# A change to a kernel

A Trainium2 kernel in Tile for eight cores. Each change is traced through the code before it is run; then its result is given, and at the end why.

## The inputs

From the reference program:

~~~python
kernel_name = 'mk_macaron_d1_jaxref_r4_28c420'
~~~

The reference program's inputs, by name, type and shape, before any split over the cores:

~~~text
L0_attn_x: bfloat16 [1, 4096, 256]
L0_attn_Wk: bfloat16 [256, 256]
L0_attn_Wq: bfloat16 [256, 256]
L0_attn_Wv: bfloat16 [256, 256]
L0_attn_Wo: bfloat16 [256, 256]
L0_attn_bo: bfloat16 [256]
L0_attn_kln_g: bfloat16 [16]
L0_attn_kln_b: bfloat16 [16]
L0_attn_qln_g: bfloat16 [16]
L0_attn_qln_b: bfloat16 [16]
L0_ffn_base_W: bfloat16 [256, 256]
L0_ffn_base_b: bfloat16 [256]
L0_ffn_shared_A: bfloat16 [16, 256]
L0_ffn_shared_B: bfloat16 [256, 16]
L0_ffn_routed_A: bfloat16 [6, 16, 256]
L0_ffn_routed_B: bfloat16 [6, 256, 16]
L0_ffn_router_W: bfloat16 [6, 256]
L0_ffn_router_b: bfloat16 [6]
~~~

## The kernel

This version passes the check below. Parts that the changes do not touch are left out, as marked.

~~~python
import concourse.bass as bass
import concourse.tile as tile
from concourse import mybir
F32 = mybir.dt.float32
F16 = mybir.dt.float16
BF16 = mybir.dt.bfloat16
I32 = mybir.dt.int32
U32 = mybir.dt.uint32
ALU = mybir.AluOpType
ACTF = mybir.ActivationFunctionType
AX = mybir.AxisListType
GROUP = [list(range(8))]
EPS = 1e-5
ONES2 = 1.0 + 16256.0 / 8388608.0
def input_shard_spec():
    return {}
def kernel(tc, ins, outs):
    nc = tc.nc
    out = outs[0]
    x = ins["L0_attn_x"]
    pid = nc.sync.partition_id()
    with (
# ... lines 23 to 26 left out
    ):
        MB = ps.tile([128, 512], F32, name="MB")
        ACC = ps.tile([128, 512], F32, name="ACC")
        def b16(bank):
            return bank.bitcast(BF16)
        x_in = cp.tile([128, 4, 256], BF16, name="x_in")
        xv = x.rearrange("o (g c p) d -> (o c) p g d", g=4, c=8)
        nc.sync.dma_start(out=x_in[:, 0:2, :], in_=xv[bass.ds(pid, 1), :, 0:2, :].rearrange("o p g d -> (o p) g d"))
        baseW = cp.tile([128, 2, 256], BF16, name="baseW")
        ext = cp.tile([128, 256], BF16, name="ext")
        nc.sync.dma_start(out=ext[0:96, :], in_=ins["L0_ffn_routed_A"].rearrange("e r i -> (e r) i"))
        bnat = cp.tile([128, 2, 113], BF16, name="bnat")
        ball = cp.tile([128, 256], BF16, name="ball")
        rb = cp.tile([128, 6], BF16, name="rb")
        wqkv = cp.tile([128, 3, 2, 256], BF16, name="wqkv")
        lnp = cp.tile([128, 4, 16], BF16, name="lnp")
        lncol = cp.tile([16, 4], BF16, name="lncol")
        wo = cp.tile([128, 2, 256], BF16, name="wo")
        bob = cp.tile([128, 256], BF16, name="bob")
# ... lines 46 to 55 left out
        for t, nm in enumerate(("L0_attn_Wq", "L0_attn_Wk", "L0_attn_Wv")):
            nc.sync.dma_start(out=wqkv[:, t, :, :], in_=ins[nm].rearrange("(c p) i -> p c i", p=128))
        for t, nm in enumerate(("L0_attn_qln_g", "L0_attn_qln_b", "L0_attn_kln_g", "L0_attn_kln_b")):
            nc.sync.dma_start(out=lnp[:, t, :], in_=ins[nm][:].partition_broadcast(128))
        for t, nm in enumerate(("L0_attn_qln_g", "L0_attn_qln_b", "L0_attn_kln_g", "L0_attn_kln_b")):
# ... lines 61 to 64 left out
        epsc = cp.tile([128, 1], F32, name="epsc")
        nc.vector.memset(epsc[:], EPS)
        tiny = cp.tile([128, 1], F32, name="tiny")
        nc.vector.memset(tiny[:], 1e-30)
        mhalf = cp.tile([128, 1], F32, name="mhalf")
        nc.vector.memset(mhalf[:], -0.5)
        ebase = cp.tile([128, 6], F32, name="ebase")
        nc.vector.memset(ebase[:], 2.718281828459045)
        hw = [cp.tile([128, 113], BF16, name=f"hw{i}") for i in range(4)]
        lgp = [cp.tile([128, 8], F32, name=f"lgp{i}") for i in range(4)]
        for i in range(4):
            nc.vector.memset(lgp[i][:, 6:8], -3.0e38)
        ident = cp.tile([128, 128], BF16, name="ident")
# ... lines 78 to 80 left out
        iota6 = cp.tile([128, 6], F32, name="iota6")
        nc.gpsimd.iota(iota6[:], pattern=[[1, 6]], base=0, channel_multiplier=0,
                       allow_small_or_imprecise_dtypes=True)
        perm = cp.tile([128, 2, 4, 16], BF16, name="perm")
# ... lines 85 to 87 left out
        cent = cp.tile([128, 2, 4, 16], BF16, name="cent")
# ... lines 89 to 94 left out
        vones = cp.tile([128, 4, 4, 8], BF16, name="vones")
# ... lines 96 to 103 left out
        sel = cp.tile([32, 4, 8, 16], BF16, name="sel")
# ... lines 105 to 107 left out
        tile16 = cp.tile([16, 8, 16], BF16, name="tile16")
# ... lines 109 to 111 left out
        rqk = [cp.tile([64, 8, 3, 128], BF16, name=f"rqk{i}") for i in range(4)]
        rqk2 = [cp.tile([128, 8, 2, 128], BF16, name=f"rqkb{i}") for i in range(4)]
        sqk = [cp.tile([128, 2, 3, 128], BF16, name=f"sqk{i}") for i in range(4)]
        vaug = [cp.tile([128, 8, 2, 32], BF16, name=f"vaug{i}") for i in range(4)]
        for i in range(4):
            nc.gpsimd.memset(rqk[i][:, :, 1:3, :].bitcast(F32), ONES2)
        wrhs = cp.tile([128, 2, 374], BF16, name="wrhs")
        def prep_base_pe():
            for oc in range(2):
                for ic in range(2):
                    nc.tensor.matmul(T[0][:, 256 * ic + 128 * oc:256 * ic + 128 * oc + 128],
                                     baseW[:, oc, 128 * ic:128 * ic + 128], ident[:], start=True, stop=True)
        def prep_ext_pe():
            for ic in range(2):
                nc.tensor.matmul(T[1][:, 118 * ic:118 * ic + 118], ext[0:118, 128 * ic:128 * ic + 128],
                                 ident[0:118, 0:118], start=True, stop=True)
        def prep_b_pe():
            for oc in range(2):
                nc.tensor.matmul(T[2][0:113, 128 * oc:128 * oc + 128], bnat[:, oc, :], ident[:],
                                 start=True, stop=True)
        serial = iter(range(1000))
        def small(shape, dt=F32):
            return cp.tile(shape, dt, name=f"small{next(serial)}")
        class Norm:
            def __init__(self, dst, src, use_act, std=None):
                self.d, self.s, self.act, self.std = dst, src, use_act, std
                self.lv, self.rs = small([128, 1]), small([128, 1])
                self.st, self.mv = small([128, 6]), small([128, 2])
            def stats(self):
                for step in self.steps().values():
                    step()
            def steps(self):
                v, a, p = nc.vector, nc.scalar, nc.gpsimd
                r = {"bn": lambda: v.bn_stats(self.st[:], self.s), "ag": lambda: v.bn_aggr(self.mv[:], self.st[:])}
                if self.std is not None:
                    r["sub"] = lambda: v.tensor_scalar(self.d, self.s, self.mv[:, 0:1], None, ALU.subtract)
                if self.act:
                    r["ln"] = lambda: a.activation(self.lv[:], self.mv[:, 1:2], ACTF.Ln, bias=epsc[:])
                    r["rs"] = lambda: a.activation(self.rs[:], self.lv[:], ACTF.Exp, scale=-0.5)
                    if self.std is not None:
                        r["sd"] = lambda: a.activation(self.std, self.lv[:], ACTF.Exp, scale=0.5)
                else:
                    r["ln"] = lambda: v.tensor_scalar(self.lv[:], self.mv[:, 1:2], EPS, None, ALU.add)
                    r["rs"] = lambda: p.tensor_tensor(self.rs[:], self.lv[:], mhalf[:], ALU.pow)
                    if self.std is not None:
                        r["sd"] = lambda: p.tensor_tensor(self.std, self.lv[:], self.rs[:], ALU.mult)
                return r
            def apply(self):
                nc.vector.tensor_scalar(self.d, self.s, self.mv[:, 0:1], self.rs[:], ALU.subtract, ALU.mult)
        class Gate:
            def __init__(self, i, pm, use_act, norm):
                self.norm = norm
                self.i, self.pm, self.act, self.lg = i, pm, use_act, lgp[i]
                self.mx, self.ix = small([128, 8]), small([128, 8], U32)
                self.ex, self.oh = small([128, 6]), small([128, 2, 6])
                self.nm, self.zz = small([128, 7]), small([128, 3])
            def select(self):
                for step in self.select_steps():
                    step()
            def weigh(self):
                for step in self.weigh_steps():
                    step()
# ... lines 174 to 179 left out
                def expo():
                    if self.act:
                        nc.scalar.activation(ex[:], ex[:], ACTF.Exp)
                    else:
                        nc.gpsimd.tensor_tensor(ex[:], ebase[:], ex[:], ALU.pow)
# ... lines 185 to 203 left out
        x1 = [cp.tile([128, 256], F32, name=f"x1_{g}") for g in range(4)]
        x1b = [cp.tile([128, 256], F32, name=f"x1b_{g}") for g in range(4)]
        x2T = [cp.tile([128, 2, 128], BF16, name=f"x2T_{i}") for i in range(4)]
        class Ffn:
            def __init__(self, g, src, dst, use_act, tag):
                self.g, self.src, self.dst, self.act = g, src, dst, use_act
                self.xh = cp.tile([128, 256], BF16, name=f"xh{tag}{g}")
                self.xhT = cp.tile([128, 2, 128], BF16, name=f"xhT{tag}{g}")
                self.hT = cp.tile([128, 128], BF16, name=f"hT{tag}{g}")
                self.part = cp.tile([128, 256], F32, name=f"part{tag}{g}")
            def norm(self):
                self.n = Norm(self.xh[:], self.src, self.act, hw[self.g][:, 112:113])
                return self.n
            def stats(self):
                self.norm().stats()
            def tr_in(self, banks, engs):
                transpose2(self.xh, self.xhT, banks, engs)
            def mm(self, pm, parts=((256, 374), (0, 256))):
                self.pm = pm
                for lo, hi in parts:
                    for ic in range(2):
                        nc.tensor.matmul(pm[:, lo:hi], self.xhT[:, ic, :], wrhs[:, ic, lo:hi],
                                         start=(ic == 0), stop=(ic == 1))
                if parts[0][0]:
                    self.gate = Gate(self.g, pm[:, 256:374], self.act, self.n)
            def partial(self):
                nc.vector.scalar_tensor_tensor(self.part[:], self.pm[:, 0:256], self.n.rs[:], self.src,
                                               ALU.mult, ALU.add)
            def tr_h(self, bank, eng):
                nc.tensor.transpose(bank[0:113, :], hw[self.g][:], ident[:])
                self.copy_h(bank, eng)
            def copy_h(self, bank, eng):
                eng(self.hT[0:113, :], bank[0:113, :])
            def lora(self, bank):
                own = bank is not None
                dst = bank if own else self.pm[:, 0:256]
                self.lora_mm(dst, own)
                self.finish(dst, own)
            def lora_mm(self, dst, own):
                nc.tensor.matmul(dst, self.hT[0:113, :], ball[0:113, :], start=own, stop=True, skip_group_check=not own)
            def finish(self, dst, own):
                nc.vector.scalar_tensor_tensor(self.dst, dst, self.n.rs[:], self.part[:] if own else self.src,
                                               ALU.mult, ALU.add)
        class Plan:
            def __init__(self):
                self.tasks, self.end = {}, {}
            def add(self, name, eng, dur, deps, fn, rank, at=0.0):
                self.tasks[name] = (eng, dur, deps, fn, rank, at)
            def run(self):
                free, left, emitted = {}, dict(self.tasks), []
                while left:
                    cands = []
                    for n, (eng, dur, deps, fn, rank, at) in left.items():
                        if all(d in self.end for d in deps):
                            t = max([at, free.get(eng, 0.0)] + [
                                self.end[d][0] + (0.19 if self.end[d][1] != eng else 0.0 if eng == "pe" else 0.13)
                                for d in deps])
                            cands.append((rank, t, n, eng, dur))
                    best = None
                    for eng in {c[3] for c in cands}:
                        mine = sorted(c for c in cands if c[3] == eng)
                        pick = mine[0]
                        for c in mine[1:]:
                            if c[1] + c[4] <= pick[1] + 0.03:
                                pick = c
                        if best is None or pick[1] < best[1]:
                            best = pick
                    rank, t, n, eng, dur = best
                    self.end[n] = (t + dur, eng)
                    free[eng] = t + dur
                    emitted.append((t, n))
                    del left[n]
                for t, n in sorted(emitted, key=lambda e: e[0]):
                    self.tasks[n][3]()
        def transpose2(src, dst, banks, engs, what=(1, 1)):
            for ic in range(2):
                if what[0]:
                    to = banks[ic] if len(banks) == 2 else banks[0][:, 128 * ic:128 * ic + 128]
                    nc.tensor.transpose(to[:, 0:128], src[:, 128 * ic:128 * ic + 128], ident[:])
            if not what[1]:
                return
            if len(banks) == 2:
                for ic in range(2):
                    engs[ic](dst[:, ic, :], banks[ic][:, 0:128])
            else:
                engs[0](dst[:], banks[0].rearrange("p (c k) -> p c k", c=2))
        wqT = cp.tile([128, 3, 2, 2, 2, 64], BF16, name="wqT")
        gb = cp.tile([128, 4], F32, name="gb")
        def prep_qkv_pe(t):
            bank = T[(1, 0, 2)[t]]
            rhs = cent if t < 2 else perm
            for kc in range(2):
                for ic in range(2):
                    nc.tensor.matmul(bank[:, 256 * ic + 128 * kc:256 * ic + 128 * kc + 128],
                                     wqkv[:, t, kc, 128 * ic:128 * ic + 128],
                                     rhs[:].rearrange("p h s d -> p (h s d)"), start=True, stop=True)
        def prep_qkv_copy(t, ic):
            bank = T[(1, 0, 2)[t]]
            srcv = bank[:, 256 * ic:256 * ic + 256].rearrange("p (k h s) -> p h k s", k=2, h=2)
            nc.scalar.copy(wqT[:, t, ic, :, :, :], srcv)
        def prep_gb_pe():
            nc.tensor.matmul(MB[:, 0:4], tile16[:].rearrange("p s d -> p (s d)"), lncol[:], start=True, stop=True)
        def prep_gb():
            nc.vector.tensor_scalar(gb[:], MB[:, 0:4], 0.25, None, ALU.mult)
        flag = cp.tile([1, 1], I32, name="flag")
        bt = cp.tile([128, 2, 2, 16], F32, name="bt")
        bs = cp.tile([128, 8], F32, name="bs")
        negu = cp.tile([128, 1], F32, name="negu")
        def bound_steps():
# ... lines 313 to 319 left out
            yield lambda: v.tensor_reduce(bs[:, 3:4], flat[:, 0, :], axis=AX.X, op=ALU.max,
                                          apply_absolute_value=True)
            def norms():
                v.tensor_reduce(bs[:, 1:3], flat[:, 1:3, :], axis=AX.X, op=ALU.add)
            def bound_roots():
                nc.scalar.activation(bs[:, 4:6], bs[:, 1:3], ACTF.Ln, bias=tiny[:])
                nc.scalar.activation(bs[:, 4:6], bs[:, 4:6], ACTF.Exp, scale=0.5)
# ... lines 327 to 332 left out
        def weave(*gens):
            gens = list(gens)
            while gens:
                for a in list(gens):
                    step = next(a, None)
                    if step is None:
                        gens.remove(a)
                    else:
                        step()
        def fill(i):
            nc.vector.tensor_scalar(rqk[i][:, :, 0, :], rqk[i][:, :, 1, :], negu[0:64, :], -1.0 / 256, ALU.mult,
                                    ALU.mult)
        class Qkv:
            def __init__(self, g, q, k, v, var, bc):
                self.g, self.b, self.var, self.bc = g, (q, k, v), var, bc
                self.sq = wp.tile([128, 2, 256], BF16, name="sq")
                self.lv = wp.tile([32, 128], F32, name="lv")
                self.rstd = wp.tile([32, 128], F16, name="rstd")
                self.qc = wp.tile([128, 2, 256], F32, name="qc")
            def mm(self, t):
                for h in range(2):
                    for ic in range(2):
                        nc.tensor.matmul(self.b[t][:, 128 * h:128 * h + 128],
                                         wqT[:, t, ic, h, :, :].rearrange("p k s -> p (k s)"), x2T[self.g][:, ic, :],
                                         start=(ic == 0), stop=(ic == 1))
            def sq_act(self, t):
                nc.scalar.activation(self.sq[:, t, :], self.b[t], ACTF.Square)
            def copy(self, t):
                nc.vector.tensor_copy(self.qc[:, t, :], self.b[t])
            def sq_dve(self, t):
                nc.vector.tensor_tensor(self.sq[:, t, :], self.qc[:, t, :], self.qc[:, t, :], ALU.mult)
            def copy_v(self, eng):
                eng(sqk[self.g][:, :, 2, :], self.b[2].rearrange("p (h n) -> p h n", h=2))
            def sum_sq(self, t, first=0):
                for h in range(2):
                    j = 2 * t + h
                    nc.tensor.matmul(self.var, vones[:, j, :, :].rearrange("p a b -> p (a b)"),
                                     self.sq[:, t, 128 * h:128 * h + 128], start=(t == first and h == 0), stop=(t != first and h == 1))
            def rs(self):
                nc.scalar.activation(self.lv[:], self.var, ACTF.Ln, bias=epsc[0:32, :])
                nc.scalar.activation(self.rstd[:], self.lv[:], ACTF.Exp, scale=-0.5)
            def spread(self, t):
                for h in range(2):
                    j = 2 * t + h
                    nc.tensor.matmul(self.bc[:, 128 * j:128 * j + 128], sel[:, j, :, :].rearrange("p s d -> p (s d)"),
                                     self.rstd[:], start=True, stop=True)
            def scale(self, t):
                nc.vector.scalar_tensor_tensor(sqk[self.g][:, :, t, :],
                                               self.qc[:, t, :].rearrange("p (h n) -> p h n", h=2),
                                               gb[:, 2 * t:2 * t + 1],
                                               self.bc[:, 256 * t:256 * t + 256].rearrange("p (h n) -> p h n", h=2),
                                               ALU.mult, ALU.mult)
            def shift(self, t, on_act):
                dst = sqk[self.g][:, :, t, :]
                if on_act:
                    nc.scalar.activation(dst, dst, ACTF.Identity, bias=gb[:, 2 * t + 1:2 * t + 2])
                else:
                    nc.vector.tensor_scalar(dst, dst, gb[:, 2 * t + 1:2 * t + 2], None, ALU.add)
        def exchange_qkv(g):
            with tc.collective(replica_groups=GROUP, shared_outs=[rqk[g][:]], sems=1, stream="main") as cc:
                (s0,) = cc.sems
                n0 = 0
                for h in range(2):
                    n0 += cc.remote_dma_broadcast_einops(
                        rqk[g][32 * h:32 * h + 16, :, :, :].rearrange("d r t n -> d r (t n)"),
                        sqk[g][:, h, :, :].rearrange("p t n -> p (t n)"),
                        remote_sem=s0, rearrange="R (S d) f -> S d R f", sizes={"S": 8})
                cc.wait_inc(s0, n0, acquire=[rqk[g][:]])
        def vprep(g, bank):
            V = b16(bank)[:, 0:512].rearrange("p (j d) -> p j d", j=8)
            for r in range(8):
                nc.tensor.transpose(V[:, r, :], rqk[g][:, r, 2, :], ident[0:64, 0:64])
            nc.vector.tensor_copy(vaug[g][:], V.rearrange("p j (h d) -> p j h d", h=2))
        def true_max(g, bank):
            band = cp.tile([128, 15 * 128], BF16, name=f"band{g}")
            nc.gpsimd.memset(band[:], 0.0)
            nc.gpsimd.affine_select(out=band[:], in_=band[:], pattern=[[-1, 15 * 128]], compare_op=ALU.is_ge,
                                    fill=-3.0e38, base=7 * 128, channel_multiplier=1)
            maxs = cp.tile([128, 2, 8], F32, name=f"maxs{g}")
            mx8 = cp.tile([128, 8], F32, name=f"mx8{g}")
            qh = cp.tile([64, 128], BF16, name=f"qh{g}")
            sm = cp.tile([128, 512], F32, name=f"sm{g}")
            for h in range(2):
                with tc.For_i(0, 8) as r:
                    ps_s = bank
                    nc.vector.tensor_copy(
                        qh[32 * h:32 * h + 16, :],
                        rqk[g][32 * h:32 * h + 16, bass.ds(r, 1), 0, :].rearrange("p o n -> p (o n)"))
                    for kg in range(2 * g + 2):
                        kgg, r0 = kg // 2, 4 * (kg % 2)
                        nc.tensor.matmul(ps_s[:], qh[32 * h:32 * h + 16, :],
                                         rqk[kgg][32 * h:32 * h + 16, r0:r0 + 4, 1, :],
                                         start=True, stop=True, tile_position=(32 * h, 0))
                        if kgg < g:
                            nc.vector.tensor_reduce(mx8[:, kg:kg + 1], ps_s[:], axis=AX.X, op=ALU.max)
                        else:
                            nc.vector.tensor_tensor(
                                sm[:], ps_s[:], band[:, bass.ds((7 + r0 - r) * 128, 512)], ALU.add)
                            nc.vector.tensor_reduce(mx8[:, kg:kg + 1], sm[:], axis=AX.X, op=ALU.max)
                    nc.vector.tensor_reduce(maxs[:, h, bass.ds(r, 1)], mx8[:, 0:2 * g + 2], axis=AX.X, op=ALU.max)
            neg = cp.tile([128, 16], BF16, name=f"neg{g}")
            nc.vector.tensor_scalar(neg[:], maxs[:].rearrange("p a r -> p (a r)"), -1.0 / 16, None, ALU.mult)
            nt = b16(bank[:])[0:16, 0:128]
            nc.tensor.transpose(nt, neg[:], ident[:])
            ns = cp.tile([16, 128], BF16, name=f"ns{g}")
            nc.vector.tensor_copy(ns[:], nt)
            nd = nc.dram_tensor(f"negd{g}", [16, 128], BF16)
            nc.sync.dma_start(out=nd[:, :], in_=ns[:])
            for h in range(2):
                nc.sync.dma_start(out=rqk[g][32 * h + 16:32 * h + 32, :, 0, :],
                                  in_=nd[8 * h:8 * h + 8, :].partition_broadcast(16))
        def guard(g, bank):
            with tc.If(unsafe == 1, preferred_fallthrough_block=False):
                true_max(g, bank)
            nc.sync.dma_start(out=rqk2[g][64:128, :, :, :], in_=rqk[g][:, :, 0:2, :])
        woT = cp.tile([128, 2, 256], BF16, name="woT")
        wop = cp.tile([128, 2, 2, 8, 16], BF16, name="wop")
        def prep_wo():
            for fc in range(2):
                nc.gpsimd.tensor_copy(wop[:, fc, :, :, :], wo[:, fc, :].rearrange("p (r h d) -> p h r d", r=8, h=2))
        def prep_wo_pe(bank):
            for fc in range(2):
                for h in range(2):
                    nc.tensor.matmul(bank[:, 256 * h + 128 * fc:256 * h + 128 * fc + 128],
                                     wop[:, fc, h, :, :].rearrange("p r d -> p (r d)"), ident[:],
                                     start=True, stop=True)
            nc.vector.tensor_copy(woT[:], bank.rearrange("p (h o) -> p h o", h=2))
        def qap(m, h, lo, w, rep):
            g, r0 = m // 2, 4 * (m % 2)
            src, p = (rqk2[g], 64 + 32 * h) if rep else (rqk[g], 32 * h)
            return src[p:p + 32, r0 + lo:r0 + lo + w, 0, :]
        def kap(b, h, rep):
            g, r = b // 8, b % 8
            src, p = (rqk2[g], 64 + 32 * h) if rep else (rqk[g], 32 * h)
            return src[p:p + 32, r, 1, :]
        def vap(b, h):
            return vaug[b // 8][:, b % 8, h, :]
        chunks = []
        for m in range(8):
            d = 4 * m
            D = [[(m, h, d, 0, 4)] for h in range(2)]
            E = [[(m, h, d + 1, 1, 3), (m, h, d + 3, 3, 1)] for h in range(2)]
# ... lines 475 to 480 left out
        accs = {}
        osend = [cp.tile([64, 1024], BF16, name=f"osend{i}") for i in range(4)]
        orcv = [cp.tile([128, 4, 128], BF16, name=f"orcv{i}") for i in range(4)]
        done_count = {m: 0 for m in range(8)}
        started = set()
        def halves_of(lo, w):
            res = []
            for half in range(2):
                a, b = max(lo, 2 * half), min(lo + w, 2 * half + 2)
                if a < b:
                    res.append((half, a - 2 * half, a - lo, b - a))
            return res
        total = {m: sum(len(halves_of(lo, w)) for c in chunks for bank in c for (mm, h, b, lo, w) in bank if mm == m)
                 for m in range(8)}
        def do_s(n):
            S = S_[n % 2]
            widths = []
            used = {0: 0, 1: 0}
            for i, bank in enumerate(chunks[n]):
                o = 0
                h0 = bank[0][1]
                rep = n >= 3 and used[h0] > 0
                used[h0] += 1
                for (m, h, b, lo, w) in bank:
                    nc.tensor.matmul(S[:, i, o:o + 128 * w], kap(b, h, rep), qap(m, h, lo, w, rep),
                                     start=True, stop=True, tile_position=((64 if rep else 0) + 32 * h, 0))
                    o += 128 * w
                widths.append(o)
            P = ppool.tile([128, 1536], BF16, name="P")
            off = sum(widths)
            nc.scalar.activation(P[:, 0:off], S[:].rearrange("p a b -> p (a b)")[:, 0:off], ACTF.Exp)
            offs, o = [], 0
            for bank in chunks[n]:
                for (m, h, b, lo, w) in bank:
                    if b >= 4 * m:
                        offs.append(o)
                    o += 128 * w
            for cls in (0, 384):
                mine = [f for f in offs if f % 512 == cls]
                if mine:
                    k = len(mine)
                    blk = P[:].rearrange("p (a b) -> p a b", b=512)[:, mine[0] // 512:mine[0] // 512 + k, cls:cls + 128]
                    nc.gpsimd.affine_select(out=blk, in_=blk, pattern=[[0, k], [1, 128]], compare_op=ALU.is_ge,
                                            fill=0.0, base=0, channel_multiplier=-1)
            return P
        def do_av(n, P):
            o = 0
            for bank in chunks[n]:
                for (m, h, b, lo, w) in bank:
                    if m not in accs:
                        a = ACC[:, 256 * (m % 2):256 * (m % 2) + 256]
                        accs[m] = (a, MB[:, 0:256] if m == 7 and not bg else a)
                    for (half, c0, po_, hwid) in halves_of(lo, w):
                        cg = h + 2 * half
                        first = (m, cg) not in started
                        started.add((m, cg))
                        done_count[m] += 1
                        nc.tensor.matmul(accs[m][half][32 * cg:32 * cg + 32, 128 * c0:128 * c0 + 128 * hwid], vap(b, h),
                                         P[:, o + 128 * po_:o + 128 * (po_ + hwid)], start=first,
                                         stop=(done_count[m] > total[m] - 4),
                                         tile_position=(0, 32 * cg), skip_group_check=True)
                    o += 128 * w
                    if done_count[m] == total[m]:
                        finish_m(m)
        def finish_m(m):
            g, half = m // 2, m % 2
            a = accs[m]
            for q in range(2):
                (nc.scalar.copy if m == 7 and q else nc.vector.tensor_copy)(
                    osend[g][:, 512 * half + 256 * q:512 * half + 256 * q + 256], a[q][64 * q:64 * q + 64, :])
            if half:
                bg.append([1, tail(g)])
        xs = [cp.tile([128, 256], BF16, name=f"xs{g}") for g in range(4)]
        xg = [cp.tile([128, 8, 256], BF16, name=f"xg{g}") for g in range(4)]
        state = {"free": False}
        def claim():
            while not state["free"]:
                yield 1
            state["free"] = False
        def release():
            state["free"] = True
        def tail(g):
            last = g == 3
            dve, act = nc.vector.tensor_copy, nc.scalar.copy
            nc.gpsimd.tensor_tensor(x1b[g][:], x1[g][:], bob[:], ALU.add)
            with tc.collective(replica_groups=GROUP, shared_outs=[orcv[g][:]], sems=1, stream="main") as cc:
                (s,) = cc.sems
# ... lines 568 to 571 left out
            yield 4
            yield from claim()
            ov = orcv[g][:].rearrange("p (h o) n -> p h o n", o=2)
            on = wp.tile([128, 2, 128], BF16, name="on")
            rl = wp.tile([128, 2, 128], F32, name="rl")
            if last:
                nc.scalar.activation(rl[:], ov[:, :, 1, :], ACTF.Ln)
                nc.scalar.activation(rl[:], rl[:], ACTF.Exp, scale=-1.0)
            else:
                nc.vector.reciprocal(rl[:], ov[:, :, 1, :])
            nc.vector.tensor_tensor(on[:], ov[:, :, 0, :], rl[:], ALU.mult)
            yield 2
            po = MB[:, 0:256]
            for h in range(2):
                nc.tensor.matmul(po, on[:, h, :], woT[:, h, :], start=(h == 0), stop=(h == 1))
            x2 = wp.tile([128, 256], F32, name="x2")
# ... lines 588 to 591 left out
            if last:
                f.tr_in([b16(MB[:])[:, 0:128], b16(ACC[:])[:, 0:128]], [dve, act])
            else:
                f.tr_in([b16(MB[:])[:, 0:256]], [dve])
            yield from rest(f)
            release()
            parts = 2 if last else 1
            w = 128 // parts
            ov = out.rearrange("o (g r p) d -> g p (o r) d", g=4, r=8)[g]
# ... lines 601 to 606 left out
            for j in range(parts):
                (nc.sync, nc.scalar)[j].dma_start(out=ov[w * j:w * j + w, :, :], in_=xg[g][w * j:w * j + w, :, :])
        def rest(f):
            yield 1
            f.mm(MB[:])
            f.gate.select()
            yield 2
            f.gate.weigh()
            f.partial()
            yield 2
            last = f.act
            f.tr_h(b16(ACC[:] if last else MB[:])[:, 0:128], nc.scalar.copy if last else nc.vector.tensor_copy)
            yield 1
            f.lora(MB[:, 0:256])
            yield 1
        bg = []
        def pump():
            for item in list(bg):
                item[0] -= 1
                while item[0] <= 0:
                    try:
                        item[0] = next(item[1])
                    except StopIteration:
                        bg.remove(item)
                        break
        def front(g):
            dve = nc.vector.tensor_copy
            f = ffns[g]
            if g == 2:
                f.tr_h(b16(MB[:])[:, 0:128], dve)
                yield 1
                f.lora(MB[:, 0:256])
            else:
                yield from claim()
                f.stats()
                yield 2
                f.tr_in([b16(MB[:])[:, 0:256]], [dve])
                yield from rest(f)
            n2 = Norm(xh2[g][:], x1[g][:], False)
            n2.stats()
            n2.apply()
            fill(g)
            yield 2
            if g == 2:
                guard(1, MB)
                vprep(1, MB[:])
                yield 1
            transpose2(xh2[g], x2T[g], [b16(MB[:])[:, 0:256]], [dve])
            yield 1
            q = Qkv(g, MB[:, 0:256], MB[:, 256:512], MB[:, 0:256], MB[0:32, 256:384], MB[:])
            q.mm(0)
            q.mm(1)
            for t in range(2):
                q.copy(t)
            for t in range(2):
                q.sq_dve(t)
            yield 2
            q.mm(2)
            q.sum_sq(0)
            q.sum_sq(1)
            q.copy_v(dve)
            yield 1
            q.rs()
            yield 1
            for t in range(2):
                q.spread(t)
            for t in range(2):
                q.scale(t)
                q.shift(t, False)
            yield 2
            exchange_qkv(g)
            if g == 2:
                prep_wo_pe(MB[:])
            yield 4
            guard(g, MB)
            vprep(g, MB[:])
            yield 1
            release()
        with tc.manual_schedule():
            with tc.psum_pool(name="p1", bufs=1) as p1:
                T = [p1.tile([128, 512], F32, name=f"T{i}") for i in range(6)]
                act, dve = nc.scalar.copy, nc.vector.tensor_copy
                ffns = [Ffn(g, x_in[:, g, :], x1[g][:], g < 3, "a") for g in range(4)]
                f2 = ffns[2]
                xh2 = [cp.tile([128, 256], BF16, name=f"xh2_{g}") for g in range(4)]
                t3, t4, mb = b16(T[3][:]), b16(T[4][:]), b16(MB[:])
                plan = Plan()
                add = plan.add
                add("base.pe", "pe", 0.43, [], prep_base_pe, 0, 11.2)
                add("ext.pe", "pe", 0.2, [], prep_ext_pe, 0, 12.8)
                add("ext", "dve", 0.31, ["ext.pe"],
                    lambda: dve(wrhs[:, :, 256:374], T[1][:, 0:236].rearrange("p (c o) -> p c o", c=2)), 0)
                add("base", "act", 0.48, ["base.pe"],
                    lambda: nc.scalar.mul(wrhs[:, :, 0:256], T[0][:].rearrange("p (c o) -> p c o", c=2), 0.5), 0.5, 13.4)
                add("b.pe", "pe", 0.21, [], prep_b_pe, 0.5, 15.3)
                add("b", "act", 0.26, ["b.pe"], lambda: nc.scalar.mul(ball[0:113, :], T[2][0:113, 0:256], 0.5), 0.5)
                for t in range(3):
                    w = ("ext", "base", "b")[t]
                    add(f"w{t}.pe", "pe", 0.43, [w], lambda t=t: prep_qkv_pe(t), 1.2, 14.6 + 0.4 * t)
                    for ic in range(2):
                        add(f"w{t}.{ic}", "act", 0.26, [f"w{t}.pe"], lambda t=t, ic=ic: prep_qkv_copy(t, ic), 1.2)
                add("gb.pe", "pe", 0.05, [], prep_gb_pe, 1.1, 20.0)
                add("gb", "dve", 0.07, ["gb.pe"], prep_gb, 1.1)
                prev = []
                for k, step in enumerate(bound_steps()):
                    eng = "act" if step.__name__ == "bound_roots" else "dve"
                    add(f"bnd{k}", eng, 0.09 if eng == "dve" else 0.33, prev, step, 1.1, 18.0)
                    prev = [f"bnd{k}"]
                for g in range(2):
                    add(f"fill{g}", "dve", 0.4, prev, lambda g=g: fill(g), 0.8 + g)
                def ffn_front(g, rank, at, tr, pm, after, pm_after):
                    f = ffns[g]
                    n = f.norm()
                    st = n.steps()
                    a = f"f{g}."
                    add(a + "bn", "dve", 0.34, [], st["bn"], rank, at)
                    add(a + "ag", "dve", 0.08, [a + "bn"], st["ag"], rank)
                    add(a + "sub", "dve", 0.2, [a + "ag"], st["sub"], rank)
                    add(a + "ln", "act", 0.19, [a + "ag"], st["ln"], rank)
                    add(a + "rs", "act", 0.1, [a + "ln"], st["rs"], rank)
                    add(a + "sd", "act", 0.1, [a + "rs"], st["sd"], rank + 0.1)
                    add(a + "tr.pe", "pe", 0.21, [a + "sub"] + after,
                        lambda: transpose2(f.xh, f.xhT, [tr], [act], (1, 0)), rank)
                    add(a + "tr", "act", 0.26, [a + "tr.pe"],
                        lambda: transpose2(f.xh, f.xhT, [tr], [act], (0, 1)), rank)
                    add(a + "mmL", "pe", 0.2, [a + "tr", "ext"] + pm_after, lambda: f.mm(pm, ((256, 374),)), rank)
                    prev, k = [a + "mmL", a + "rs"], 0
                    gate = {}
                    def step(kind, k):
                        if kind not in gate:
                            gate[kind] = list(getattr(f.gate, kind)())
                        gate[kind][k]()
                    for kind, seq in (("select_steps", (("lg", "dve", 0.14), ("mx", "dve", 0.08), ("ex", "dve", 0.13),
                                                        ("xp", "act", 0.1), ("ix", "dve", 0.08), ("oh", "dve", 0.08))),
                                      ("weigh_steps", (("w0", "dve", 0.09), ("w1", "dve", 0.08), ("w2", "dve", 0.08),
                                                       ("w3", "dve", 0.08), ("w4", "dve", 0.07), ("w5", "dve", 0.08),
                                                       ("hw", "dve", 0.25)))):
                        for k, (nm, eng, dur) in enumerate(seq):
                            deps = {"ix": ["mx"], "oh": ["ix"], "w0": ["oh", "xp"], "w1": ["xp"], "w2": ["w0"],
                                    "w3": ["w0"], "w4": ["w1", "w2"], "hw": ["w5", "w3", "mmB"]}.get(nm)
                            add(a + nm, eng, dur, [a + d for d in deps] if deps else prev,
                                lambda kind=kind, k=k: step(kind, k), rank)
                            prev = [a + nm]
                    add(a + "mmB", "pe", 0.43, [a + "lg", "base"], lambda: f.mm(pm, ((0, 256),)), rank)
                def ffn_back(g, rank, tr, tr_eng):
                    f = ffns[g]
                    a = f"f{g}."
                    n2 = Norm(xh2[g][:], x1[g][:], True)
                    st = n2.steps()
                    add(a + "h.pe", "pe", 0.11, [a + "hw", a + "sd"], lambda: nc.tensor.transpose(tr[0:113, 0:128], hw[g][:], ident[:]),
                        rank)
                    add(a + "h", "act", 0.16, [a + "h.pe"], lambda: f.copy_h(tr[:, 0:128], act), rank)
                    add(a + "lora", "pe", 0.21, [a + "h", "b"], lambda: f.lora_mm(f.pm[:, 0:256], False), rank)
                    add(a + "x1", "dve", 0.4, [a + "lora"], lambda: f.finish(f.pm[:, 0:256], False), rank)
                    add(a + "bn2", "dve", 0.34, [a + "x1"], st["bn"], rank)
                    add(a + "ag2", "dve", 0.08, [a + "bn2"], st["ag"], rank)
                    add(a + "ln2", "act", 0.19, [a + "ag2"], st["ln"], rank)
                    add(a + "rs2", "act", 0.1, [a + "ln2"], st["rs"], rank)
                    add(a + "ap", "dve", 0.32, [a + "rs2"], n2.apply, rank)
                    add(a + "to.pe", "pe", 0.21, [a + "ap"],
                        lambda: transpose2(xh2[g], x2T[g], [tr], [act], (1, 0)), rank)
                    add(a + "to", tr_eng, 0.2 if tr_eng == "dve" else 0.26, [a + "to.pe"],
                        lambda: transpose2(xh2[g], x2T[g], [tr], [act if tr_eng == "act" else dve], (0, 1)), rank)
                def qkv(g, rank, q, banks):
                    a = f"f{g}."
                    for t in range(3):
                        add(a + f"m{t}", "pe", 0.43, [a + "to", f"w{t}.1"] + banks[t], lambda t=t: q.mm(t), rank + 0.1 * (t == 2))
                    add(a + "c0", "dve", 0.33, [a + "m0"], lambda: q.copy(0), rank)
                    add(a + "s1", "act", 0.25, [a + "m1"], lambda: q.sq_act(1), rank)
                    add(a + "s0", "act", 0.25, [a + "c0"], lambda: q.sq_act(0), rank)
                    add(a + "c1", "dve", 0.33, [a + "s1"], lambda: q.copy(1), rank)
                    add(a + "v1", "pe", 0.21, [a + "s1"] + banks[3], lambda: q.sum_sq(1, 1), rank)
                    add(a + "v0", "pe", 0.21, [a + "s0", a + "v1"], lambda: q.sum_sq(0, 1), rank)
                    add(a + "rs3", "act", 0.6, [a + "v0"], q.rs, rank)
                    for t in range(2):
                        add(a + f"b{t}", "pe", 0.21, [a + "rs3"] + banks[4], lambda t=t: q.spread(t), rank)
                    add(a + "sc0", "dve", 0.4, [a + "b0", a + "b1", "gb"], lambda: q.scale(0), rank)
                    add(a + "sc1", "dve", 0.4, [a + "b1", "gb", a + "c1"], lambda: q.scale(1), rank)
                    add(a + "sh0", "act", 0.4, [a + "sc0"], lambda: q.shift(0, True), rank)
                    add(a + "sh1", "dve", 0.2, [a + "sc1"], lambda: q.shift(1, False), rank)
                    add(a + "cv", "act", 0.26, [a + "m2"], lambda: q.copy_v(act), rank)
                    add(a + "xch", "pool", 1.6, [a + "sh0", a + "sh1", a + "cv", f"fill{g}"], lambda: exchange_qkv(g), rank)
                q0 = Qkv(0, T[0][:, 0:256], T[1][:, 0:256], T[2][:, 0:256], T[3][0:32, 0:128], T[5][:])
                q1 = Qkv(1, T[4][:, 0:256], T[3][:, 0:256], T[5][:, 256:512], T[5][0:32, 0:128], ACC[:])
                ffn_front(0, 0, 12.23, t3[:, 0:256], T[5][:], [], [])
                ffn_front(1, 1, 12.23, t4[:, 0:256], ACC[:], [], [])
                ffn_front(2, 2, 14.5, mb[:, 0:256], MB[:], ["gb"], [])
                add("f2.pt", "dve", 0.4, ["f2.mmB"], f2.partial, 2)
                add("wo", "pool", 0.8, ["f1.xch"], prep_wo, 2)
                ffn_back(0, 0, t3[:, 0:256], "dve")
                ffn_back(1, 1, t4[:, 0:256], "act")
                qkv(0, 0, q0, [["w1.1"], ["w0.1"], ["w2.1"], [], ["f0.x1"]])
                qkv(1, 1, q1, [[], ["f0.rs3"], ["f0.sc1"], ["f0.sc1"], ["f1.x1"]])
                plan.run()
                unsafe = nc.values_load(flag[0:1, 0:1], min_val=0, max_val=1,
                                        skip_runtime_bounds_check_because="0 or 1")
                guard(0, T[0])
                vprep(0, ACC[:])
            bg.append([1, front(2)])
            bg.append([1, front(3)])
            pend = []
            with tc.psum_pool(name="p3", bufs=1, reuse_waits="tile") as p3:
                S_ = [p3.tile([128, 3, 512], F32, name=f"S3{i}") for i in range(2)]
                for n in range(len(chunks)):
                    P = do_s(n)
                    pend.append((n, P))
                    if len(pend) > 3 or (len(pend) > 2 and n == len(chunks) - 1):
                        do_av(*pend.pop(0))
                        do_av(*pend.pop(0))
                    pump()
            for a in pend:
                do_av(*a)
            while bg:
                pump()
~~~

## The check

Each version is built for the chip and then run in the instruction-level simulator with its race detector on. The run must end, and the outputs must be finite and agree with the reference within bounds. A version can fail by a data race, a semaphore race, a deadlock, NaN or inf, wrong values, a read of memory that it has not written, or a refusal by the build. The simulator fills memory that was never written with NaN and refuses most reads of bytes that still belong to an earlier tile. Tile gives a tile its slot at its first write; tiles of one tag take their slots in the order in which the code first writes them, while other ready work may be reordered; a deadlock over slots is found when the kernel is built.

## Change 1, to the kernel above

~~~diff
--- before.py
+++ after.py
@@ -273,8 +273,10 @@
                     free[eng] = t + dur
                     emitted.append((t, n))
                     del left[n]
-                for t, n in sorted(emitted, key=lambda e: e[0]):
-                    self.tasks[n][3]()
+                self.order = sorted(emitted, key=lambda e: e[0])
+            def emit(self, until):
+                while self.order and self.order[0][0] < until:
+                    self.tasks[self.order.pop(0)[1]][3]()
         def transpose2(src, dst, banks, engs, what=(1, 1)):
             for ic in range(2):
                 if what[0]:
@@ -629,19 +631,24 @@
                     except StopIteration:
                         bg.remove(item)
                         break
+        def late(plan, t_s):
+            k = 1
+            while plan.order:
+                plan.emit(t_s + 1.2 * k)
+                k += 1
+                yield 1
+            prep_wo()
+            vprep(0, ACC[:])
+            release()
         def front(g):
             dve = nc.vector.tensor_copy
             f = ffns[g]
-            if g == 2:
-                f.tr_h(b16(MB[:])[:, 0:128], dve)
-                yield 1
-                f.lora(MB[:, 0:256])
-            else:
-                yield from claim()
+            yield from claim()
+            if g == 3:
                 f.stats()
                 yield 2
                 f.tr_in([b16(MB[:])[:, 0:256]], [dve])
-                yield from rest(f)
+            yield from rest(f)
             n2 = Norm(xh2[g][:], x1[g][:], False)
             n2.stats()
             n2.apply()
@@ -772,7 +779,7 @@
                     for t in range(3):
                         add(a + f"m{t}", "pe", 0.43, [a + "to", f"w{t}.1"] + banks[t], lambda t=t: q.mm(t), rank + 0.1 * (t == 2))
                     add(a + "c0", "dve", 0.33, [a + "m0"], lambda: q.copy(0), rank)
-                    add(a + "s1", "act", 0.25, [a + "m1"], lambda: q.sq_act(1), rank)
+                    add(a + "s1", "act", 0.25, [a + "m1"] + ([a + "s0"] if g else []), lambda: q.sq_act(1), rank)
                     add(a + "s0", "act", 0.25, [a + "c0"], lambda: q.sq_act(0), rank)
                     add(a + "c1", "dve", 0.33, [a + "s1"], lambda: q.copy(1), rank)
                     add(a + "v1", "pe", 0.21, [a + "s1"] + banks[3], lambda: q.sum_sq(1, 1), rank)
@@ -782,26 +789,40 @@
                         add(a + f"b{t}", "pe", 0.21, [a + "rs3"] + banks[4], lambda t=t: q.spread(t), rank)
                     add(a + "sc0", "dve", 0.4, [a + "b0", a + "b1", "gb"], lambda: q.scale(0), rank)
                     add(a + "sc1", "dve", 0.4, [a + "b1", "gb", a + "c1"], lambda: q.scale(1), rank)
-                    add(a + "sh0", "act", 0.4, [a + "sc0"], lambda: q.shift(0, True), rank)
+                    if g:
+                        add(a + "sh0", "dve", 0.2, [a + "sc0"], lambda: q.shift(0, False), rank)
+                    else:
+                        add(a + "sh0", "act", 0.4, [a + "sc0"], lambda: q.shift(0, True), rank)
                     add(a + "sh1", "dve", 0.2, [a + "sc1"], lambda: q.shift(1, False), rank)
                     add(a + "cv", "act", 0.26, [a + "m2"], lambda: q.copy_v(act), rank)
                     add(a + "xch", "pool", 1.6, [a + "sh0", a + "sh1", a + "cv", f"fill{g}"], lambda: exchange_qkv(g), rank)
                 q0 = Qkv(0, T[0][:, 0:256], T[1][:, 0:256], T[2][:, 0:256], T[3][0:32, 0:128], T[5][:])
-                q1 = Qkv(1, T[4][:, 0:256], T[3][:, 0:256], T[5][:, 256:512], T[5][0:32, 0:128], ACC[:])
+                q1 = Qkv(1, MB[:, 0:256], MB[:, 256:512], ACC[:, 0:256], ACC[0:32, 256:384], MB[:])
                 ffn_front(0, 0, 12.23, t3[:, 0:256], T[5][:], [], [])
                 ffn_front(1, 1, 12.23, t4[:, 0:256], ACC[:], [], [])
-                ffn_front(2, 2, 14.5, mb[:, 0:256], MB[:], ["gb"], [])
-                add("f2.pt", "dve", 0.4, ["f2.mmB"], f2.partial, 2)
-                add("wo", "pool", 0.8, ["f1.xch"], prep_wo, 2)
+                n = f2.norm()
+                st = n.steps()
+                prev = []
+                for nm, eng, dur in (("bn", "dve", 0.34), ("ag", "dve", 0.08), ("sub", "dve", 0.2), ("ln", "act", 0.19),
+                                     ("rs", "act", 0.1), ("sd", "act", 0.1)):
+                    add("f2." + nm, eng, dur, prev, st[nm], 2, 14.5)
+                    prev = ["f2." + nm]
+                add("f2.tr.pe", "pe", 0.21, ["f2.sub", "f1.tr"],
+                    lambda: transpose2(f2.xh, f2.xhT, [t4[:, 256:512]], [act], (1, 0)), 2)
+                add("f2.tr", "act", 0.26, ["f2.tr.pe"],
+                    lambda: transpose2(f2.xh, f2.xhT, [t4[:, 256:512]], [act], (0, 1)), 2)
+                f2.act = False
                 ffn_back(0, 0, t3[:, 0:256], "dve")
                 ffn_back(1, 1, t4[:, 0:256], "act")
                 qkv(0, 0, q0, [["w1.1"], ["w0.1"], ["w2.1"], [], ["f0.x1"]])
-                qkv(1, 1, q1, [[], ["f0.rs3"], ["f0.sc1"], ["f0.sc1"], ["f1.x1"]])
+                qkv(1, 1, q1, [["gb"], ["f1.c0"], ["f1.x1"], ["f1.x1"], ["f1.c1"]])
                 plan.run()
+                t_s = plan.end["f0.xch"][0]
+                plan.emit(t_s)
                 unsafe = nc.values_load(flag[0:1, 0:1], min_val=0, max_val=1,
                                         skip_runtime_bounds_check_because="0 or 1")
                 guard(0, T[0])
-                vprep(0, ACC[:])
+            bg.append([0, late(plan, t_s)])
             bg.append([1, front(2)])
             bg.append([1, front(3)])
             pend = []
~~~

### Trace

1. Hunks in order.
 - `Plan.run` no longer emits. It stores `self.order`, and `emit(until)` emits tasks whose start is below `until`.
 - New `late(plan, t_s)` generator: emits 1.2 of plan time per pump, then `prep_wo()`, `vprep(0, ACC[:])`, `release()`.
 - `front`: g == 2 now starts with `claim()` and runs the whole of `rest(f)`; g == 3 keeps its own norm and transpose.
 - `f1.s1` gains a dependency on `f1.s0`.
 - `f1.sh0` moves from ScalarE to VectorE.
 - `q1` moves from T[4], T[3], T[5], ACC to MB and ACC.
 - f2's front shrinks to norm, subtract and transpose into `t4[:, 256:512]`; `f2.act = False` follows.
 - After `plan.run()`: `plan.emit(t_s)` with `t_s` the planned end of `f0.xch`, then the flag load and `guard(0, T[0])`; `late` is put first in `bg` with count 0.

2. Does splitting the emission break the order of producers and consumers? Every task's t is at least the end of each dependency, and all durations are positive, so sorting by t keeps dependencies first. `emit` pops from the front only. The order inside the plan is kept.

3. Can a late task touch a T bank after pool p1 closes? The f1 tasks that use T[4] are `f1.tr`, `f1.h`, `f1.to`; f2 uses T[4] in `f2.tr`. `t_s` includes the 1.6 of `f0.xch` and, before it, the whole chain m, c, s, v, rs3, b, sc, sh of group 0, about 5 more after `f0.to`. `f1.to` trails `f0.to` by roughly one rank of contention, so it starts well before `t_s`. `q1` itself has no T operand: `Qkv(1, MB[:, 0:256], MB[:, 256:512], ACC[:, 0:256], ACC[0:32, 256:384], MB[:])`. No T access is left late by this estimate.

4. The q1 banks. m0 writes MB 0:256, c0 reads it, m1 waits for c0 and writes MB 256:512; `s1` and `c1` read that; `spread` writes all of MB (512 columns) after `f1.c1`. m2 writes ACC 0:256, and `sum_sq` writes ACC 256:384 on partitions 0-31. Two accumulation groups share the bank ACC, but m2's two pairs and the v1/v0 group could interleave: v1 opens with start, and an m2 `start=True` between v1 and v0 would clear the v bits. On PE, v0 depends on s0 and v1. With the new `s1` after `s0`, s0 is finished before v1 starts, so v0 is ready as soon as v1 ends and at rank 1 it precedes m2's rank 1.1; or m2 comes before v1. The Trainium skill's PSUM page says a second `first_mm` clears the bits of an open group in the same bank and quadrant, and the added dependency is what keeps the pair together. Closed.

5. f2's objects. `n = f2.norm()` sets `self.n` and builds the step closures while `act` is true, so the Ln/Exp forms stay. `rest(f2)` runs `f.mm(MB[:])` with the default parts, so `parts[0][0]` is 256 and the Gate is made. `last = f.act` is now False, so `tr_h` goes to MB on VectorE. `partial` writes `part` before `lora` with `own` true. `xhT` was written by `f2.tr`. All are written before they are read.

6. Is `vaug[0]` written before the first `do_av`? Loop n appends, then calls `do_av` twice when `len(pend) > 3`, so first at n=3, before that trip's pump. `late` starts at count 0: pump n=0 emits to t_s+1.2, pump n=1 to t_s+2.4. If the order is empty then, pump n=2 runs `vprep(0, ACC[:])`, in time. The f1 chain after `f1.to` is about 6, against `f0.to`'s about 5 plus 1.6, so `f1.xch` begins before t_s+2.4 if f1 lags f0 by less than about 2.9. Likely, but not provable exactly from the printed durations. So `release()` comes at pump n=2 at the earliest.

7. When does group 1's guard now run? The item `front(2)` polls `claim()` on each pump. At n=2 `late` releases, and `front(2)`, next in the list, claims in the same pump. `rest` then yields 1: n=3 `f.mm`, select; yield 2: n=5 weigh, partial; yield 2: n=7 `tr_h`; yield 1: n=8 `lora`; yield 1: n=9 `n2.stats()`, `n2.apply()`, `fill(2)`; yield 2: n=11 `guard(1, MB)`, `vprep(1, MB[:])`. Before the change: n=0 `tr_h`, n=1 `lora` through `fill`, n=3 `guard(1, MB)`. So the guard moves from pump 3 to pump 11 or later.

8. Who writes `rqk2[1]`? Only `nc.sync.dma_start(out=rqk2[g][64:128, :, :, :], in_=rqk[g][:, :, 0:2, :])` inside `guard`. No memset touches `rqk2`; the memset at the top covers `rqk[i]` alone. Who reads it? `qap(m, h, lo, w, rep)` with `g = m // 2` and `rep` true takes `rqk2[g]` at partitions 64 + 32h, so any replicated bank with m = 2 or 3 reads `rqk2[1]`.

9. Which n first reaches m = 2? The chunk assembly is partly left out (lines 475 to 480). The counts it works on are fixed by the work: m has 4m full key blocks per head and the diagonal banks D, E and a width-2 rest. That is 5 or 6 banks for m=0 and 13 or 14 for m=1, 18 to 20 banks in all. `S_` holds three banks per chunk, so m = 0 and 1 fill about 6 or 7 chunks. Only m = 0 and 1 have queries in group 0; every other m needs group 1 or above. Hence by n of about 7 a chunk with m ≥ 2 is issued, whatever order is used within m ≥ 2. To reach n=12 on m ≤ 1 alone, chunks would have to average under 1.7 banks of the three.

10. Is the replicated form really taken there? `rep = n >= 3 and used[h0] > 0`. With three banks and two heads, two banks share `h0`, so the second one has rep true in each full chunk. So `do_s(7)` or so issues a matmul whose moving operand is `rqk2[1][64 + 32 * h : ...]`, four to five trips before the DMA that fills it is written in the code. `tc.manual_schedule()` surrounds the earlier part only, but no reordering helps: Tile derives read-after-write from the order of the code, so this read has no writer at all. The tile has not even had its first write.

11. Remaining places. `guard(2)` shifts from pump 15 to about 23, while m=4 begins around chunk 24: near, but apparently in time. `vaug[1]` is written at pump 11 and is read by `do_av` for b ≥ 8, also in m=2 chunks and so also at risk. `prep_wo` moves into `late` before `prep_wo_pe` in `front(2)`. `sh0` on VectorE with `gb` as a pointer scalar is legal.

12. Weighing. The split plan, the MB/ACC layout and f2's state close. The delay of `guard(1)` does not: `rqk2[1]` is consumed before its only writer. It is met on every schedule, given the chunk counts. The simulator's NaN fill could surface as NaN, but the first event is the read of bytes that nothing has written. The forecast is a failure by a read of unwritten memory.

Verdict before the run: it reads memory that it has not written, or goes out of bounds (chance of passing: 8 in 100).

### Result

The version read memory that it had not written, or went out of bounds.

~~~text
concourse.bass_interp.WorkerFailure: Worker process crashed during simulation: 1 (exit code 1), 2 (exit code 1), 3 (exit code 1), 4 (exit code 1), 5 (exit code 1), 6 (exit code 1), 7 (exit code 1), 8 (exit code 1)
Worker 1 raised RuntimeError: Attempt to read data for sbuf tensor vaug0_211 (id: 48) accessed memory that's uninitialized
(The other workers' errors are in this exception's `raised`, and on stderr.)
~~~

## Trying a fix

Worker 1 reports an uninitialized read of `vaug0_211` (id 48), group 0's value tile. Its only writer, `vprep(0, ACC[:])`, now follows `while plan.order:` in `late`. That loop emits to t_s+1.2 and t_s+2.4 at pumps 0 and 1; with tasks left, pump 2 emits and yields again. At n=3, `len(pend) > 3` calls `do_av(0, P)` before pump 3. The added open-ended loop is the trigger; q1 and `vprep` must also finish with ACC before `do_av` accumulates there. The same slip hits `rqk2[1]`: `guard(1, MB)` slid to pump 11 or later, though m≤1 fills only six or seven chunks. `guard(2, MB)` at 23 is marginal: 72 banks precede m=4, so likely chunk 24 or later. The repair drains by pump 2, guards group 1 at pump 3 before MB is reused, and guards group 2 by 20.

~~~diff
--- before.py
+++ after.py
@@ -633,9 +633,8 @@
                         break
         def late(plan, t_s):
-            k = 1
-            while plan.order:
+            for k in (1, 2):
                 plan.emit(t_s + 1.2 * k)
-                k += 1
                 yield 1
+            plan.emit(float("inf"))
             prep_wo()
             vprep(0, ACC[:])
@@ -645,5 +644,9 @@
             f = ffns[g]
             yield from claim()
-            if g == 3:
+            if g == 2:
+                yield 1
+                guard(1, MB)
+                vprep(1, MB[:])
+            else:
                 f.stats()
                 yield 2
@@ -654,9 +657,5 @@
             n2.apply()
             fill(g)
-            yield 2
-            if g == 2:
-                guard(1, MB)
-                vprep(1, MB[:])
-                yield 1
+            yield 1 if g == 2 else 2
             transpose2(xh2[g], x2T[g], [b16(MB[:])[:, 0:256]], [dve])
             yield 1
@@ -685,5 +684,5 @@
             if g == 2:
                 prep_wo_pe(MB[:])
-            yield 4
+            yield 2 if g == 2 else 4
             guard(g, MB)
             vprep(g, MB[:])
~~~

All of q1 and `vprep(0, ACC[:])` precede the first `do_av`. `guard(1, MB)` returns to pump 3, its place in the passing kernel, and `guard(2, MB)` comes at pump 20. Later tails may keep `bg` nonempty when m=7 starts, which selects the ordinary ACC layout. The left-out Gate lines with `f2.act` false and the left-out chunk order remain risks, as does a collision in the new MB and ACC layout. A pass is more likely than not. Chance of passing: 72 in 100.

The patched version passed the check.

The run confirms that the patched version passes; it was not run on a chip. The patch cures the fault and gives up pacing past two slices: the plan's remainder comes in pump 2. The try's "at 23" is false: with `release()` in pump 3 at the earliest, `guard(2, MB)` would have come at 24 or later. Its chunk counts guess at left-out lines, so the hunks moving group 1's and group 2's guards are not proven separately.

## Why change 1 failed

The deciding rule is the check's, seen in the message: a tile's bytes must be written before a plain matmul, as here, reads them. Tile orders a read after the writes that the code places before it; with none there, the read has nothing to wait for.

Before the change `vprep(0, ACC[:])` stood ahead of the chunk loop, so no plan length could move it past a `do_av`. A chip would be harmed too: the matmul would take whatever bytes were there (not run).

The trace in hindsight. The class came true by a wrong cause: steps 8 to 10 and 12 blamed `rqk2[1]`, the message names `vaug0`.

Step 6 asked the deciding question and let it go: "in time", "Likely". The message implies a task at or past t_s + 2.4.

Step 10: "surrounds the earlier part only" is false; the chunk loop is indented inside `with tc.manual_schedule()`.

Step 12's "the first event" was `vaug0`, before a chunk near 7, and its claim that the split plan closes is false.

Step 7's pump 11 becomes at least 12, and step 11's 23 at least 24, so its "apparently in time" for `guard(2)` is unsupported. Steps 9 to 11 lean on left-out chunk lines, step 3 on an estimate, so step 12's "on every schedule" is unsupported too. The `rqk2[1]` fault was not run by itself; the patched version places `guard(1, MB)` at pump 3, as before the change.

To carry over. When a buffer's first write moves into a generator that advances once per loop trip, count the trips until that write in the worst case and compare it with the trip of the first read, including whether the read precedes the pump within its trip.
